# A change to a kernel

A Trainium2 kernel in raw Bass. Each change is traced through the code before it is run; then its result is given, and at the end why.

## The inputs

The reference program's inputs, by name, type and shape:

~~~text
x: float32 [4, 256, 128]
ctx_512: float32 [4, 256, 64]
L0_attn_in_w_cls: float32 [384, 128]
L0_attn_in_b_cls: float32 [384]
L0_attn_out_w_cls: float32 [128, 128]
L0_attn_out_b_cls: float32 [128]
L0_attn_in_w_loc: float32 [384, 128]
L0_attn_in_b_loc: float32 [384]
L0_attn_out_w_loc: float32 [128, 128]
L0_attn_out_b_loc: float32 [128]
L0_xattn_Wk: float32 [128, 128]
L0_xattn_bk: float32 [128]
L0_xattn_Wq: float32 [128, 128]
L0_xattn_bq: float32 [128]
L0_xattn_Wv: float32 [128, 128]
L0_xattn_bv: float32 [128]
L0_xattn_Wck: float32 [64, 128]
L0_xattn_bck: float32 [128]
L0_xattn_Wcq: float32 [128, 128]
L0_xattn_bcq: float32 [128]
L0_xattn_Wcv: float32 [64, 128]
L0_xattn_bcv: float32 [128]
L0_xattn_Wp: float32 [128, 128]
L0_xattn_bp: float32 [128]
L0_ffn_norm_weight: float32 [128]
L0_ffn_router_weight: float32 [16, 128]
L0_ffn_router_bias: float32 [16]
L0_ffn_fc1_weight: float32 [16, 512, 128]
L0_ffn_fc1_bias: float32 [16, 512]
L0_ffn_fc2_weight: float32 [16, 128, 512]
L0_ffn_fc2_bias: float32 [16, 128]
L1_attn_w_ln_z: float32 [128, 128]
L1_attn_b_ln_z: float32 [128]
L1_attn_w_dt: float32 [128, 128]
L1_attn_b_dt: float32 [128]
L1_attn_w_y: float32 [128, 128]
L1_attn_b_y: float32 [128]
L1_attn_w_yact: float32 [128, 128]
L1_attn_b_yact: float32 [128]
L1_attn_h0: float32 [128]
L1_attn_w_fc: float32 [512, 128]
L1_attn_b_fc: float32 [512]
L1_attn_w_fcact: float32 [512, 128]
L1_attn_b_fcact: float32 [512]
L1_attn_w_out: float32 [128, 512]
L1_attn_b_out: float32 [128]
L1_attn_g_sio: float32 [128]
L1_attn_g_ffn: float32 [128]
L1_xattn_Wq: float32 [128, 128]
L1_xattn_bq: float32 [128]
L1_xattn_Wk: float32 [64, 128]
L1_xattn_bk: float32 [128]
L1_xattn_Wv: float32 [64, 128]
L1_xattn_bv: float32 [128]
L1_xattn_Wo: float32 [128, 128]
L1_xattn_bo: float32 [128]
L1_ffn_Wr: float32 [128, 8]
L1_ffn_W1: float32 [8, 128, 192]
L1_ffn_W2: float32 [8, 192, 128]
L1_ffn_W3: float32 [8, 128, 192]
~~~

## The kernel

This version passes the check below. Parts that the changes do not touch are left out, as marked.

~~~python
import concourse.bass as bass
from concourse import mybir
from collections import namedtuple
from contextlib import ExitStack
F32 = mybir.dt.float32
BF16 = mybir.dt.bfloat16
U32 = mybir.dt.uint32
ALU = mybir.AluOpType
ACT = mybir.ActivationFunctionType
AX = mybir.AxisListType
BATCH, SEQ, D = 4, 256, 128
CTX_D = 64
HEADS, HD = 16, 8
WIN = 16
P = 128
TILES = BATCH * SEQ // P
# ... lines 17 to 19 left out
CAP = TOK // E0
PAIRS = E0 // 2
FT = F0 // P
# ... lines 23 to 29 left out
LN_EPS, MOE_EPS, RMS_EPS = 1e-5, 1e-5, 1e-6
# ... lines 31 to 60 left out
    def __init__(self, kind, b, name, qT, kvT, rows, w, cols, vrow, out=None, first=None):
        self.kind, self.b, self.name = kind, b, name
        self.qT, self.kvT, self.rows = qT, kvT, rows
        self.w, self.cols, self.vrow = w, cols, vrow
# ... lines 65 to 69 left out
def memory(nc, ctx):
# ... lines 71 to 76 left out
    m.dve_done, m.dve_count = ctx.enter_context(nc.semaphore("dve_done")), [0]
# ... lines 78 to 80 left out
    m.bank = [ctx.enter_context(nc.psum_tensor(f"bank{i}", [P, 512], F32)) for i in range(8)]
    m.w128 = sb("w128", [P, len(W128), D])
# ... lines 83 to 85 left out
    m.cols = sb("cols", [P, len(COLS)])
# ... lines 87 to 93 left out
    m.w_fc = sb("w_fc", [P, FF])
    m.w_act = sb("w_act", [P, FF])
# ... lines 96 to 104 left out
    m.ident = sb("ident", [P, P])
# ... lines 106 to 119 left out
    m.hid = sb("hid", [P, 2, 512])
    m.rden = sb("rden", [P, QT, HEADS])
    m.y = [sb(f"y{i}", [P, QT, D]) for i in range(2)]
    m.yT = sb("yT", [P, SEQ])
# ... lines 124 to 126 left out
    m.rstd = sb("rstd", [P, TILES])
    m.veps = sb("veps", [P, TILES])
# ... lines 129 to 131 left out
def col(m, name):
    return m.cols[:, COLS.index(name):COLS.index(name) + 1]
# ... lines 134 to 137 left out
def w128(m, name):
    return m.w128[:, W128.index(name), :]
# ... lines 140 to 149 left out
def chain(engine, sem, count=None):
    count = [0] if count is None else count
    def link(ins):
        count[0] += 1
        ins.then_inc(sem, 1)
        engine.wait_ge(sem, count[0])
    return link
class ClassToken:
    def __init__(self, nc, m, dram, ctx):
        self.nc, self.m, self.dram = nc, m, dram
        def sem(n):
            m.stage_sems.append(nc.alloc_semaphore("pre_" + n))
            return m.stage_sems[-1]
# ... lines 163 to 182 left out
    def sync(self, sp, slot):
        m, dram = self.m, self.dram
        if slot == 0:
            sp.dma_start(m.xT[0][:, :], dram["xT"]).then_inc(self.in_x, 16)
            sp.dma_start(m.w128[:, :, :], dram["w128"]).then_inc(self.in_w, 16)
            sp.dma_start(m.cols[:, HEAD_COLS:], dram["cols"][:, HEAD_COLS:]).then_inc(self.in_c, 16)
            by_head = dram["cols"].rearrange("(d g h) c -> g d h c", d=HD, g=2)
            for g in range(2):
                sp.dma_start(m.cols[P // 2 * g:P // 2 * (g + 1), 0:HEAD_COLS], by_head[g, :, :, 0:HEAD_COLS]).then_inc(self.in_c, 16)
# ... lines 192 to 197 left out
        if slot in S_LOADS:
# ... lines 199 to 204 left out
            if i == FC_PARTS:
                sp.dma_start(m.w_fc[:, :], dram["w_fcT"]).then_inc(m.mlp_loaded, 16)
            if i == FC_PARTS + 1:
                sp.dma_start(m.w_act[:, :], dram["w_actT"]).then_inc(m.mlp_loaded, 16)
# ... lines 209 to 259 left out
    def tensor(self, pe, slot):
        m, t, B = self.m, self.nc.tensor, self.m.bank
# ... lines 262 to 265 left out
        if slot == S_CLS[0]:
            t.matmul(B[3][:, 0:BATCH], w128(m, "cls_q"), m.xT[0][:, 0:TOK:SEQ], start=True, stop=True).then_inc(self.s_q, 1)
# ... lines 268 to 270 left out
            for i in range(TILES):
                t.matmul(B[2 + 3 * (i // 4)][:, (i % 4) * D:(i % 4 + 1) * D], m.xT[0][:, i * P:(i + 1) * P],
                         w128(m, "cls_v"), start=True, stop=True).then_inc(self.s_v, 1)
# ... lines 274 to 302 left out
    def scalar(self, act, slot):
        m, s, B = self.m, self.nc.scalar, self.m.bank
        link = chain(act, self.achain, self.act_count)
# ... lines 306 to 308 left out
        if slot == S_CLS[0] + 1:
            act.wait_ge(self.s_q, 1)
            link(s.activation(self.q4[:, :], B[3][:, 0:BATCH], ACT.Identity, bias=scol(m, "cls_q"), scale=SCALE))
            for c in range(2):
                act.wait_ge(self.s_k, c + 1)
                s.activation(self.kc[:, 512 * c:512 * c + 512], B[c][:, :], ACT.Identity,
                             bias=col(m, "cls_k")).then_inc(self.s_ke, 1)
        if slot == S_CLS[1] + 5:
            act.wait_ge(self.s_nm, 1)
            for b in range(BATCH):
                link(s.activation(self.pc[:, b, :], B[3 + b // 2][0:HEADS, (b % 2) * SEQ:(b % 2 + 1) * SEQ], ACT.Exp,
                                  bias=self.negm[:, b:b + 1], accum_out=self.den[:, b:b + 1]))
            s.copy(self.rd[:, :], self.den[:, :]).then_inc(self.s_ex, 1)
    def vector(self, dve, slot):
        m, v, B = self.m, self.nc.vector, self.m.bank
        link = chain(dve, m.dve_done, m.dve_count)
        if slot == 0:
# ... lines 326 to 328 left out
            for name in H128[0:2]:
                v.tensor_copy(half_dim_head(h128(m, name)), dim_half_head(w128(m, name))).then_inc(self.halves, 1)
        if slot == S_CLS[0] + 1:
            for name in H128[2:]:
                v.tensor_copy(half_dim_head(h128(m, name)), dim_half_head(w128(m, name))).then_inc(self.halves, 1)
            dve.wait_ge(self.const, 8)
            dve.wait_ge(self.achain, 2)
            v.tensor_tensor(self.qblk[:, :, :], self.hmask[:, :].unsqueeze(1).broadcast_to([P, BATCH, HEADS]),
                            self.q4[:, :].unsqueeze(2).broadcast_to([P, BATCH, HEADS]), ALU.mult).then_inc(self.s_qe, 1)
            dve.wait_ge(self.in_rows, 16)
            for c in range(2):
                dve.wait_ge(self.s_v, 4 * c + 4)
                v.tensor_tensor(self.vc[:, 4 * c:4 * c + 4, :], B[2 + 3 * c][:, :].rearrange("p (t e) -> p t e", e=D),
                                row(m, "cls_v").unsqueeze(1).broadcast_to([P, 4, D]), ALU.add).then_inc(self.s_ve, 1)
# ... lines 343 to 351 left out
        if slot == S_CLS[1] + 6:
            dve.wait_ge(self.s_ex, 1)
            link(v.reciprocal(self.negm[:, :], self.rd[:, :]))
            v.tensor_tensor(self.pc[:, :, :], self.pc[:, :, :], self.negm[:, :].unsqueeze(2).broadcast_to([HEADS, BATCH, SEQ]),
                            ALU.mult).then_inc(self.s_pn, 1)
# ... lines 357 to 359 left out
        if slot == S_CLS[3] + 1:
            dve.wait_ge(self.m1_full, self.m1_no["cls", 1] + 1)
            v.tensor_tensor(self.cx[:, :, :], B[7][:, 0:BATCH * HEADS].rearrange("p (b h) -> p b h", h=HEADS),
                            self.hmask[:, :].unsqueeze(1).broadcast_to([P, BATCH, HEADS]), ALU.mult).then_inc(self.m1_read, 1)
            dve.wait_ge(self.m1_read, self.m1_no["cls", 1] + 1)
            v.tensor_reduce(self.cc[:, :], self.cx[:, :, :], AX.X, ALU.add).then_inc(self.s_cxe, 1)
        if slot == S_CLS[4] + 1:
            dve.wait_ge(self.m1_full, self.m1_no["cls", 2] + 1)
            v.tensor_tensor(m.cls_z[:, :, :], B[7][0:1, :].rearrange("p (b d) -> p b d", d=D),
                            m.x[0][0:1, 0:TILES:QT, :], ALU.add).then_inc(self.m1_read, 1)
# ... lines 370 to 384 left out
F_GATED = 8
# ... lines 386 to 415 left out
def keep_warm(nc, m, bank, times):
    for _ in range(times):
        nc.tensor.matmul(bank[:, :], m.identb[:, :], m.causal_qk[:, 0:4, :], start=True, stop=True)
# ... lines 419 to 432 left out
def attention_pipeline(nc, m, jobs, tag, max_banks, side=None, then=None, cleared=False, fill=16, dve_first=False, tight=False):
# ... lines 434 to 443 left out
    B = m.bank
# ... lines 445 to 452 left out
    def kept_by(engine, n, heads=HEADS):
# ... lines 454 to 456 left out
    scaled = [n for n in outs if jobs[n].out["xT"] is None]
# ... lines 458 to 465 left out
    with ctx:
        def sem(n):
            m.stage_sems.append(nc.alloc_semaphore(tag + n))
            return m.stage_sems[-1]
# ... lines 470 to 540 left out
        def _(pool):
            g = nc.gpsimd
            two = [P, 2, SEQ]
            def splitting(n, step):
# ... lines 545 to 554 left out
                if step == 1:
                    g.tensor_copy(parts[:, 3:6:2, 0, :], parts[:, 0, 0:1, :].broadcast_to(two)).then_inc(split, 1)
                    g.tensor_copy(parts[:, 1:3, 1, :], parts[:, 0, 1:2, :].broadcast_to(two)).then_inc(split, 1)
# ... lines 558 to 566 left out
                if step == 5 and j.out:
# ... lines 568 to 570 left out
                    g.tensor_tensor(m.xres[:, t, :], j.out["x"][:, t, :],
                                    row(m, j.out["bias"]).unsqueeze(1).broadcast_to([P, QT, D]),
                                    ALU.add).then_inc(res_ready, 1)
# ... lines 574 to 593 left out
            for slot in range(slots):
# ... lines 595 to 606 left out
                if n is not None and jobs[n].out:
# ... lines 608 to 610 left out
                    if n in scaled:
                        scaled_variance(nc, m.veps[:, QT:2 * QT], m.mv[:, 0:QT, 1], MOE_EPS).then_inc(veps_ready, 1)
                    g.tensor_scalar(m.veps[:, 0:QT], m.mv[:, 0:QT, 1], LN_EPS, None, ALU.add).then_inc(veps_ready, 1)
                    pool.wait_ge(veps_ready, i + 1 + sum(k <= n for k in scaled))
# ... lines 615 to 620 left out
        def _(pe):
            t = nc.tensor
            for slot in range(slots):
# ... lines 624 to 742 left out
                for k in range(QT):
                    n, r = inside(slot, S_PV + k)
                    if n is not None and r % 4 == 0:
# ... lines 746 to 762 left out
                        for a, b in zip(cuts, cuts[1:]):
                            for i in range(4):
                                h = 4 * g + i
                                lo = (g // 2) * SEQ
                                ins = t.matmul(PV[n % len(PV)][32 * i:32 * i + 32, lo + a:lo + b],
                                               m.vaug[n % 4][:, k, h, :], m.prob[h % 8][:, o0 + a - q0:o0 + b - q0],
                                               start=(k == 0 and g % 2 == 0), stop=(k == 1 and g % 2 == 1),
                                               skip_group_check=True)
# ... lines 771 to 775 left out
        def _(act):
            s = nc.scalar
            for slot in range(slots):
# ... lines 779 to 781 left out
                if n is not None:
# ... lines 783 to 787 left out
                    s.activation(m.qk32[n % 2][:, SEQ:2 * SEQ], M0[:, SEQ:2 * SEQ], ACT.Identity,
                                 bias=j.cols[1]).then_inc(m0_read, 1)
# ... lines 790 to 796 left out
                if n is not None:
# ... lines 798 to 802 left out
                    s.sem_inc(nmT_in, 1)
                n = late(slot, YT, 1)
                if n is not None and jobs[n].out:
# ... lines 806 to 809 left out
                    s.copy(m.yT[:, :], M0[:, 0:SEQ]).then_inc(m0_read, 1)
                    act.wait_ge(m0_read, m0_no["yt", n] + 1)
                    s.sem_inc(yT_in, 1)
                n = late(slot, X1T, 1)
                if n is not None and n in x1ts:
# ... lines 815 to 818 left out
                    s.sem_inc(x1T_in, 1)
# ... lines 820 to 836 left out
        def _(dve):
            v = nc.vector
            link = chain(dve, m.dve_done, m.dve_count)
            def split_first():
# ... lines 841 to 845 left out
                v.tensor_copy(parts[:, 3:6:2, 0, :], parts[:, 0, 0:1, :].broadcast_to(two)).then_inc(split, 1)
                v.tensor_copy(parts[:, 1:3, 1, :], parts[:, 0, 1:2, :].broadcast_to(two)).then_inc(split, 1)
# ... lines 848 to 856 left out
            for slot in range(slots):
# ... lines 858 to 862 left out
                if n is not None:
# ... lines 864 to 875 left out
                    v.sem_inc(v_in, 1)
# ... lines 877 to 882 left out
                if n is not None:
# ... lines 884 to 898 left out
                    v.sem_inc(y_ready, 1)
                n = late(slot, OUT, 1)
                if n is not None and jobs[n].out:
# ... lines 902 to 906 left out
                    v.tensor_tensor(m.z[:, :, :], M1[:, 0:SEQ].rearrange("p (q d) -> p q d", q=QT),
                                    m.xres[:, ts, :], ALU.add).then_inc(m1_read, 1)
# ... lines 909 to 941 left out
                if n is not None and r < len(jobs[n].units):
# ... lines 943 to 947 left out
                    v.tensor_reduce(m.nmax[n % 2][:, qt, h0:h0 + nh],
                                    MX[c % NMX][:, 0:nh * (k1 - k0)].rearrange("p (h k) -> p h k", h=nh),
                                    AX.X, ALU.max, negate=True).then_inc(max_read, 1)
            if then:
                then.vector_on(dve)
def layer0_attention(nc, m, dram):
    with ExitStack() as ctx:
# ... lines 955 to 958 left out
        for b in range(BATCH):
            j = Job(LOCAL, b, "local", m.xT[0], m.xT[0], P, (h128(m, "loc_q"), h128(m, "loc_k"), w128(m, "loc_v")),
                    (scol(m, "loc_q"), col(m, "loc_k")), row(m, "loc_v"),
                    out=dict(w=w128(m, "loc_o"), bias="loc_o", x=m.x[0], y=m.x[1], xT=m.xT[1], cls=True, wait=None))
            j.out_of = None
            jobs.append(j)
        for b in range(BATCH):
# ... lines 966 to 969 left out
            j = Job(FULL, b, "cross", m.xT[1], m.ctxT, CTX_D, (h128(m, "cross_q"), h64(m, "cross_k"), w64(m, "cross_v")),
                    (scol(m, "cross_q"), col(m, "cross_k")), row(m, "cross_v"), first=True,
                    out=dict(w=w128(m, "self_o"), bias="self_o", x=m.x[1], y=m.x[2], xT=None, cls=False, wait=b + 1))
# ... lines 973 to 976 left out
def layer1_cross(nc, m, router, last_norm, top2):
    jobs = []
    for b in range(BATCH):
        j = Job(FULL, b, "enc", m.xT[1], m.ctxT, CTX_D, (h128(m, "enc_q"), h64(m, "enc_k"), w64(m, "enc_v")),
                (scol(m, "enc_q"), col(m, "enc_k")), row(m, "enc_v"),
                out=dict(w=w128(m, "enc_o"), bias="enc_o", x=m.x[1], y=m.x[2], xT=m.xT[0], cls=False, wait=None))
# ... lines 983 to 986 left out
def expert_choice(nc, m, dram, ctx, rec):
    part = Core()
    sem = lambda n: m.ctx.enter_context(nc.semaphore("moe_" + n))
    sb = lambda n, s, d=F32: ctx.enter_context(nc.sbuf_tensor("moe_" + n, s, d))
    B = m.bank
# ... lines 992 to 996 left out
    xn = a[:, 16384:17408].rearrange("p (t d) -> p t d", t=TILES)
    xnl = bf(17408, 1536).rearrange("p (l t d) -> p l t d", l=3, t=TILES)
    xeT = a[:, 18944:19968]
    xnT = m.xT[0]
# ... lines 1001 to 1020 left out
    gate = sb("gate", [P, TILES, E0])
# ... lines 1022 to 1035 left out
    hid = [m.hid[:, i, :].rearrange("p (a b c) -> p a b c", a=2, c=CAP) for i in range(2)]
# ... lines 1037 to 1051 left out
    x2, x3 = m.x[2], m.x[0]
# ... lines 1053 to 1083 left out
    def gpsimd(pool, slot):
        g = nc.gpsimd
        link = chain(pool, pchain, pool_count)
# ... lines 1087 to 1097 left out
        g.tensor_tensor(pmod[:, :], pmod[:, :], pm64[:, :], ALU.add).then_inc(const, 1)
# ... lines 1099 to 1106 left out
        g.sem_inc(const, 1)
# ... lines 1108 to 1119 left out
    def gpsimd_on(pool):
        g = nc.gpsimd
        link = chain(pool, pchain, pool_count)
# ... lines 1123 to 1132 left out
        for k in range(4):
# ... lines 1134 to 1136 left out
            g.tensor_tensor(m.rms[:, ts], m.veps[:, ts], m.eps[:, 0:1].broadcast_to([P, 2]), ALU.pow).then_inc(rms_ready, 1)
            pool.wait_ge(rms_ready, k + 1)
        rec.gpsimd_on(pool)
    def turned(bank, first, last, done):
        for i in range(first, last):
            ins = nc.tensor.transpose(bank[:, (i - first) * P:(i - first + 1) * P], m.x[1][:, i, :], m.ident[:, :])
        ins.then_inc(done, 1)
# ... lines 1144 to 1147 left out
    def tensor(pe, slot):
        t, M1 = nc.tensor, B[7]
        if slot == S_NORM_COL:
            pe.wait_ge(part.m1_read, part.m1_no["norm_col", 0])
            t.transpose(M1[:, 0:P], row(m, "moe_norm"), m.ident[:, :]).then_inc(part.m1_full, 1)
# ... lines 1153 to 1164 left out
    def tensor_on(pe):
# ... lines 1166 to 1172 left out
        for q in range(QT):
            t.transpose(B[4][:, q * P:(q + 1) * P], logits[:, q * P:(q + 1) * P], m.ident[:, :]).then_inc(lgT_mm, 1)
# ... lines 1175 to 1179 left out
        t.matmul(B[2][:, 1:2], of_expert[:, :], ranks[:, 0, SEQ - 1:SEQ], start=False, stop=True, skip_group_check=True).then_inc(count_mm, 1)
# ... lines 1181 to 1249 left out
    def scalar(act, slot):
# ... lines 1251 to 1259 left out
        for k, (at, sequences) in enumerate(S_ROUTED):
# ... lines 1261 to 1264 left out
    def scalar_on(act):
# ... lines 1266 to 1271 left out
        s.activation(gate[:, :, :], lgT[:, :, :], ACT.Exp).then_inc(ex_in, 1)
# ... lines 1273 to 1275 left out
        for r in range(PAIRS):
# ... lines 1277 to 1279 left out
            s.activation(hact[r % 2][:, :, :, :], hid[r % 2][:, :, :, :], ACT.Gelu).then_inc(h_act, 1)
# ... lines 1281 to 1287 left out
    def vector(dve, slot):
        v = nc.vector
        link = chain(dve, m.dve_done, m.dve_count)
# ... lines 1291 to 1297 left out
        for i, at in enumerate(S_MERGE):
            if slot == at:
                draw(link, three, pooled[:, 0:CAP], three, i)
    def vector_on(dve):
        v = nc.vector
        link = chain(dve, m.dve_done, m.dve_count)
# ... lines 1304 to 1307 left out
        v.sem_inc(gathered, 1)
        for i in range(CAP // 8):
            draw(link, pooled, highest, pooled, i)
            if i == CAP // 16 - 1:
                v.sem_inc(drawn, 1)
# ... lines 1313 to 1315 left out
        for k, op in enumerate((ALU.is_gt, ALU.is_equal)):
            link(v.tensor_scalar(compared[:, k, :], logits, fact[:, 0:1], None, op))
        for k in range(2):
            link(v.tensor_tensor_scan(ranks[:, k, :], ones[:, :], compared[:, k, :], 0.0, ALU.mult, ALU.add))
        v.sem_inc(counted, 1)
        dve.wait_ge(count_mm, 1)
        link(v.tensor_copy(fact[:, 1:3], B[2][:, 0:2]))
        for k in range(2):
            link(v.scalar_tensor_tensor(out=placed[:, k, :], in0=ranks[:, k, :], scalar=fact[:, 1 + k:2 + k], in1=compared[:, k, :],
                                        op0=ALU.add, op1=ALU.mult))
        link(v.tensor_scalar(kept, placed[:, 1, :], float(CAP), None, ALU.is_le))
        link(v.tensor_tensor(kept, kept, placed[:, 1, :], ALU.mult))
        v.tensor_tensor(posb[:, :], placed[:, 0, :], kept, ALU.add).then_inc(pos_ready, 1)
        dve.wait_ge(lgT_mm, QT)
        by_seq = lambda x: x.rearrange("p (q b e) -> p b q e", q=QT, b=BATCH)[:, :, :, 0:E0]
        by_tile = lambda x: x.rearrange("p (b q) e -> p b q e", b=BATCH)
        lt = by_seq(B[4][:, 0:QT * P])
        top = red[:, :].rearrange("p (b q) -> p b q", b=BATCH)
        link(v.tensor_reduce(top, lt, AX.X, ALU.max))
        v.tensor_tensor(by_tile(lgT[:, :, :]), lt, top.unsqueeze(3).broadcast_to([P, BATCH, QT, E0]), ALU.subtract).then_inc(lgT_in, 1)
        dve.wait_ge(posT_mm, QT)
        v.tensor_copy(by_tile(posT[:, :, :]), by_seq(B[5][:, 0:QT * P // 2].bitcast(BF16))).then_inc(posT_in, 1)
        dve.wait_ge(posT_in, 1)
        for i in range(TILES):
            v.tensor_tensor(onehot[:, i, :].rearrange("p (e s) -> p e s", e=E0),
                            iota_s[:, :].unsqueeze(1).broadcast_to([P, E0, CAP]),
                            posT[:, i, :].unsqueeze(2).broadcast_to([P, E0, CAP]), ALU.is_equal).then_inc(oh_ready, 1)
# ... lines 1343 to 1346 left out
        def bias_in(r):
# ... lines 1348 to 1350 left out
            v.tensor_tensor(hid[r % 2][:, :, :, :].rearrange("p o f c -> p (o f) c"),
                            B[r % 2][:, :].rearrange("p (g c) -> p g c", c=CAP),
                            b1[:, 2 * r:2 * r + 2, :].rearrange("p o f -> p (o f)").unsqueeze(2).broadcast_to([P, 2 * FT, CAP]),
                            ALU.add).then_inc(h_in, 1)
        def softmax():
            dve.wait_ge(ex_in, 1)
            link(v.tensor_reduce(red[:, :], gate[:, :, :], AX.X, ALU.add))
            link(v.reciprocal(inv[:, :], red[:, :]))
            link(v.tensor_tensor(gate[:, :, :], gate[:, :, :], inv[:, :].unsqueeze(2).broadcast_to([P, TILES, E0]), ALU.mult))
            link(v.tensor_scalar(pick[:, :, :], posT[:, :, :], 1.0, None, ALU.is_ge))
            link(v.tensor_tensor(gate[:, :, :], gate[:, :, :], pick[:, :, :], ALU.mult))
        def assigned():
            link(v.tensor_reduce(red[:, :], gate[:, :, :], AX.X, ALU.add))
            link(v.tensor_scalar(inv[:, :], red[:, :], 0.0, None, ALU.is_equal))
            link(v.tensor_tensor(red[:, :], red[:, :], inv[:, :], ALU.add))
            link(v.reciprocal(inv[:, :], red[:, :]))
            link(v.tensor_tensor(gate[:, :, :], gate[:, :, :], inv[:, :].unsqueeze(2).broadcast_to([P, TILES, E0]), ALU.mult))
        def gate_terms():
            link(v.tensor_copy(gl[:, :, 0, :], gate[:, :, :]))
            link(v.tensor_tensor(grem[:, :, :], gate[:, :, :], gl[:, :, 0, :], ALU.subtract))
            link(v.tensor_copy(gl[:, :, 1, :], grem[:, :, :]))
            v.tensor_tensor(gl[:, :, 2, :], grem[:, :, :], gl[:, :, 1, :], ALU.subtract).then_inc(gl_ready, 1)
        def slot_gates(r):
            dve.wait_ge(gs_mm, 1)
            for half in range(2):
                e = 2 * r + half
                part = B[6][64 * half:64 * half + 64, r * 3 * E0:(r + 1) * 3 * E0].rearrange("p (l e) -> p l e", l=3)
                ins = v.tensor_reduce(gslot[64 * half:64 * half + 64, r:r + 1], part[:, :, e], AX.X, ALU.add)
            ins.then_inc(gs_in, 1)
        def weighed(c):
# ... lines 1381 to 1383 left out
            link(v.tensor_tensor(part, B[4 + c][:, :].rearrange("p (r d) -> p r d", d=D), b2[:, 4 * c:4 * c + 4, :], ALU.add))
            link(v.tensor_tensor(part, part, gslot[:, 4 * c:4 * c + 4].unsqueeze(2).broadcast_to([P, 4, D]), ALU.mult))
# ... lines 1386 to 1415 left out
            dve.wait_ge(out_mm, 2 * k + 2)
            for i in (2 * k, 2 * k + 1):
                link(v.bn_stats(m.stats[:, i, :], out_rows(i)))
            for i in (2 * k, 2 * k + 1):
                ins = v.bn_aggr(m.mv[:, i, :], m.stats[:, i, :])
            ins.then_inc(var_ready, 1)
        def norm_out(k):
            dve.wait_ge(var_ready, k + 1)
            dve.wait_ge(rms_ready, k + 1)
            for i in (2 * k, 2 * k + 1):
                ins = v.tensor_scalar(m.x[1][:, i, :], out_rows(i), m.mv[:, i, 0:1], m.rms[:, i:i + 1], ALU.subtract, ALU.mult)
            if k % 2:
                ins.then_inc(rec.xn_ready, 1)
        spread_of(0)
        spread_of(1)
        norm_out(0)
        spread_of(2)
        norm_out(1)
        spread_of(3)
        norm_out(2)
        norm_out(3)
        rec.vector_on(dve)
    part.sync, part.gpsimd, part.tensor, part.scalar, part.vector = sync, gpsimd, tensor, scalar, vector
    part.sync_on, part.gpsimd_on, part.tensor_on, part.scalar_on, part.vector_on = sync_on, gpsimd_on, tensor_on, scalar_on, vector_on
    return part
def recurrence(nc, m, dram, ctx):
    part = Core()
    sem = lambda n: m.ctx.enter_context(nc.semaphore("rec_" + n))
    sb = lambda n, s, d=F32: ctx.enter_context(nc.sbuf_tensor("rec_" + n, s, d))
    B = m.bank
    a = m.arena
    x3, xr = m.x[0], m.x[2]
    xnT, xn = m.xT[0], m.x[1]
    zg, fg, og, sg, h, yT = [a[:, 8192 + 1024 * i:9216 + 1024 * i] for i in range(6)]
    hid = [a[:, 14336:16384].rearrange("p (f t) -> p f t", f=FT), a[:, 12288:14336].rearrange("p (f t) -> p f t", f=FT)]
    sq = [m.qk32[i][:, :].rearrange("p (t d) -> p t d", d=D) for i in range(2)]
    sil = [m.hid[:, i, :] for i in range(2)]
    ndt = sb("ndt", [P, 1])
    table = sb("table", [P, 1])
    ms_ready, rs_ready, xn_ready, tr_mm, tr_in = [sem(n) for n in ("ms_ready", "rs_ready", "xn_ready", "tr_mm", "tr_in")]
    p_mm, p_in, sg_in, neg, h_ready, y_mm, y_in, yt_mm = [sem(n) for n in (
        "p_mm", "p_in", "sg_in", "neg", "h_ready", "y_mm", "y_in", "yt_mm")]
    ffn_mm, s_in, hid_in, out_mm, var_ready, rstd_ready, zf = [sem(n) for n in (
# ... lines 1459 to 1469 stand in the diff
        g = nc.gpsimd
        def power(c, done, count):
            g.tensor_tensor(m.rstd[:, tiles(c)], m.veps[:, tiles(c)], m.eps[:, 0:1].broadcast_to([P, 4]), ALU.pow).then_inc(done, 1)
            pool.wait_ge(done, count)
        def rows_back():
            link = chain(pool, factors)
            link(g.tensor_scalar(m.rstd[:, :], m.mv[:, :, 1], LN_EPS, None, ALU.add))
            link(g.tensor_tensor(m.rstd[:, :], m.rstd[:, :], m.eps[:, 0:1].broadcast_to([P, TILES]), ALU.pow))
            link(g.tensor_tensor(m.rstd[:, :], m.rstd[:, :], m.veps[:, :], ALU.mult))
            link(g.tensor_tensor(m.rstd[:, :], m.rstd[:, :], m.rms[:, :], ALU.mult))
            for c in range(2):
                pool.wait_ge(xn_ready, c + 1)
                g.tensor_tensor(x3[:, tiles(c), :], xn[:, tiles(c), :], m.rstd[:, tiles(c)].unsqueeze(2).broadcast_to([P, 4, D]),
                                ALU.mult).then_inc(scaled_in, 1)
            pool.wait_ge(scaled_in, 2)
        rows_back()
        stack_rest(nc, m, rest, 0)
# ... lines 1487 to 1493 stand in the diff
        pool.wait_ge(var_ready, 1)
        power(0, rstd_ready, 1)
    def tensor_on(pe):
        t = nc.tensor
# ... lines 1498 to 1524 stand in the diff
                for f in range(FT):
# ... lines 1526 to 1546 stand in the diff
        unit(4)
        product_first()
        unit(5)
        unit(6)
        unit(7)
        pe.wait_ge(zf, 1)
        for i in range(4):
            ins = t.transpose(B[0][:, i * P:(i + 1) * P], m.x[1][:, i, :], m.ident[:, :])
        ins.then_inc(xt_mm, 1)
    def scalar_on(act):
# ... lines 1557 to 1584 stand in the diff
        for u in range(2, 2 * FT):
            silu(u)
        act.wait_ge(xt_mm, 1)
        s.copy(m.xT[1][:, cols(0)], B[0][:, :]).then_inc(xt_in, 1)
    def vector_on(dve):
        v = nc.vector
# ... lines 1591 to 1607 stand in the diff
        def gate(c):
            dve.wait_ge(sg_in, c + 1)
            link(v.scalar_tensor_tensor(out=sg[:, cols(c)], in0=B[4 + 3 * c][:, :], scalar=col(m, "yact"), in1=sg[:, cols(c)],
                                        op0=ALU.add, op1=ALU.mult))
        def gated(c):
# ... lines 1613 to 1630 stand in the diff
            link(v.tensor_tensor(xr[:, tiles(0), :], xr[:, tiles(0), :], by_tile(B[0][:, :]), ALU.add))
            for i in range(4):
                link(v.bn_stats(m.stats[:, i, :], xr[:, i, :]))
            for i in range(4):
                ins = v.bn_aggr(m.mv[:, i, :], m.stats[:, i, :])
            link(ins)
            v.tensor_scalar(m.veps[:, tiles(0)], m.mv[:, tiles(0), 1], LN_EPS, None, ALU.add).then_inc(var_ready, 1)
        def norm_first():
            dve.wait_ge(rstd_ready, 1)
# ... lines 1640 to 1655 stand in the diff
        hidden(0)
        residual(1)
        for u in range(1, FT + 1):
            hidden(u)
        spread_first()
        hidden(FT + 1)
        norm_first()
        for u in range(FT + 2, 2 * FT):
            hidden(u)
    part.sync_on, part.gpsimd_on, part.tensor_on, part.scalar_on, part.vector_on = sync_on, gpsimd_on, tensor_on, scalar_on, vector_on
    return part
class LastNorm:
    def __init__(self, nc, m, hid):
        self.nc, self.m, self.hid = nc, m, hid
        self.table = m.sb("late_table", [P, 1])
        sem = lambda n: m.ctx.enter_context(nc.semaphore("late_" + n))
        self.uses = [(S_NORMED, "normed", 0)]
        self.var_ready, self.rstd_ready, self.z_ready, self.out_mm, self.exp_in = [sem(n) for n in (
            "var_ready", "rstd_ready", "z_ready", "out_mm", "exp_in")]
    def sync(self, sp, slot):
        pass
    def gpsimd(self, pool, slot):
        m = self.m
        if slot == S_POWER:
            pool.wait_ge(self.var_ready, 1)
            self.nc.gpsimd.tensor_tensor(m.rstd[:, 4:TILES], m.veps[:, 4:TILES], m.eps[:, 0:1].broadcast_to([P, 4]),
                                                                                      ALU.pow).then_inc(self.rstd_ready, 1)
            pool.wait_ge(self.rstd_ready, 1)
            shift = m.rms[:, 4:TILES]
            self.nc.gpsimd.tensor_tensor(shift, m.mv[:, 4:TILES, 0], m.rstd[:, 4:TILES], ALU.mult).then_inc(self.rstd_ready, 1)
            pool.wait_ge(self.rstd_ready, 2)
            self.nc.gpsimd.tensor_scalar(shift, shift, -1.0, None, ALU.mult).then_inc(self.rstd_ready, 1)
            pool.wait_ge(self.rstd_ready, 3)
        if slot == S_NEEDED:
            pool.wait_ge(self.z_ready, 1)
    def tensor(self, pe, slot):
        m = self.m
        if slot == S_PRODUCT:
            for i in range(4):
                for f in range(FT):
                    ins = self.nc.tensor.matmul(m.bank[1][:, i * D:(i + 1) * D], self.hid[:, f, i * P:(i + 1) * P],
                                                m.w_out[:, f, :], start=(f == 0), stop=(f == FT - 1))
            ins.then_inc(self.out_mm, 1)
        if slot == S_MAX:
            pe.wait_ge(self.var_ready, 1)
        if slot == S_NORMED:
            pe.wait_ge(self.m1_read, self.m1_no["normed", 0])
            pe.wait_ge(self.z_ready, 1)
            for i in range(4):
                ins = self.nc.tensor.transpose(m.bank[7][:, i * P:(i + 1) * P], m.x[1][:, 4 + i, :], m.ident[:, :])
# ... lines 1706 to 1708 left out
    def scalar(self, act, slot):
        m = self.m
        if slot == S_SUMMED:
            self.nc.scalar.activation(self.table[:, :], m.eps[:, 0:1], ACT.Exp).then_inc(self.exp_in, 1)
        if slot == S_NORM:
            act.wait_ge(self.rstd_ready, 3)
            for i in range(4, TILES):
                ins = self.nc.scalar.activation(m.x[1][:, i, :], m.x[2][:, i, :], ACT.Identity, bias=m.rms[:, i:i + 1],
                                                scale=m.rstd[:, i:i + 1])
# ... lines 1718 to 1721 left out
    def vector(self, dve, slot):
        m, v = self.m, self.nc.vector
        link = chain(dve, m.dve_done, m.dve_count)
        xr, second = m.x[2], slice(4, TILES)
        if slot == S_SUMMED:
            dve.wait_ge(self.out_mm, 1)
            link(v.tensor_tensor(xr[:, second, :], xr[:, second, :], m.bank[1][:, :].rearrange("p (t d) -> p t d", d=D), ALU.add))
            for i in range(4, TILES):
                link(v.bn_stats(m.stats[:, i, :], xr[:, i, :]))
# ... lines 1731 to 1733 left out
            v.tensor_scalar(m.veps[:, second], m.mv[:, second, 1], LN_EPS, None, ALU.add).then_inc(self.var_ready, 1)
class Router:
    def __init__(self, nc, m, out, ctx):
        self.nc, self.m, self.out = nc, m, out
        sem = lambda n: m.ctx.enter_context(nc.semaphore("top_" + n))
        sb = lambda n, s, d=F32: ctx.enter_context(nc.sbuf_tensor("top_" + n, s, d))
        self.uses = [(slot, "lg", n) for n, slot in enumerate(S_LOGITS)] + [(S_COMB, "comb", 0)]
# ... lines 1741 to 1767 left out
    def gaps(self, link, c):
        v, ts = self.nc.vector, slice(4 * c, 4 * c + 4)
        link(v.tensor_copy(self.idxf[:, ts, :], self.idx[:, ts, 0:2]))
        v.tensor_tensor(self.w[:, ts, :], self.top[:, ts, 0:2], self.top[:, ts, 0:1].broadcast_to([P, 4, 2]),
# ... lines 1772 to 1776 left out
    def weights(self, dve, link, c):
# ... lines 1778 to 1780 left out
        link(v.tensor_reduce(den, w, AX.X, ALU.add))
        link(v.reciprocal(den, den))
        link(v.tensor_tensor(w, w, den.unsqueeze(2).broadcast_to([P, 4, 2]), ALU.mult))
    def combination(self, dve, link, c):
        v, ts = self.nc.vector, slice(4 * c, 4 * c + 4)
        dve.wait_ge(self.iot, 2)
        for k, t in enumerate((self.comb, self.comb2)):
            link(v.tensor_tensor(t[:, ts, :], self.iota_e[:, :].unsqueeze(1).broadcast_to([P, 4, E1]),
                                 self.idxf[:, ts, k:k + 1].broadcast_to([P, 4, E1]), ALU.is_equal))
            link(v.tensor_tensor(t[:, ts, :], t[:, ts, :], self.w[:, ts, k:k + 1].broadcast_to([P, 4, E1]), ALU.mult))
        v.tensor_tensor(self.comb[:, ts, :], self.comb[:, ts, :], self.comb2[:, ts, :], ALU.add).then_inc(self.combined, 1)
    def turn(self, pe, bank, c):
        pe.wait_ge(self.combined, c + 1)
        for i in range(4):
            ins = self.nc.tensor.transpose(bank[0:E1, i * P:(i + 1) * P], self.comb[:, 4 * c + i, :], self.m.ident[:, :])
        return ins
    def turned(self, bank, c):
        return self.nc.scalar.copy(self.combT[:, 512 * c:512 * c + 512], bank[0:E1, :])
# ... lines 1799 to 1832 left out
    def scalar(self, act, slot):
        if slot == S_WEIGHTS + 1:
            self.exponentials(act, 0)
        if slot == S_COMB + 1:
            act.wait_ge(self.m1_full, self.m1_no["comb", 0] + 1)
            self.turned(self.m.bank[7], 0).then_inc(self.m1_read, 1)
            act.wait_ge(self.m1_read, self.m1_no["comb", 0] + 1)
            self.nc.scalar.sem_inc(self.cT_in, 1)
    def vector(self, dve, slot):
        m, v = self.m, self.nc.vector
        link = chain(dve, m.dve_done, m.dve_count)
        for n, first in enumerate(S_LOGITS):
# ... lines 1845 to 1859 left out
class Top2:
    def __init__(self, nc, m, out, router):
        self.nc, self.m, self.out, self.router = nc, m, out, router
        sem = lambda n: m.ctx.enter_context(nc.semaphore("top_" + n))
        B, a = m.bank, m.arena
# ... lines 1865 to 1867 left out
        self.hid = [a[:, 16384 + 512 * i:16896 + 512 * i] for i in range(2)]
        self.sil = [a[:, 17408 + 512 * i:17920 + 512 * i] for i in range(2)]
        self.acc = ([B[4]] * 4, [B[5], B[5], B[6], B[6]])
        self.hg_mm, self.s_in, self.gs_in, self.hid_in, self.cT_mm, self.o_mm, self.pair_mm = [sem(n) for n in (
# ... lines 1872 to 1875 left out
        m, t, B = self.m, self.nc.tensor, self.m.bank
# ... lines 1877 to 1892 left out
    def project(self, pe, u):
        t, m = self.nc.tensor, self.m
        c, f = divmod(u, HT)
        pe.wait_ge(self.hid_in, u + 1)
# ... lines 1897 to 1907 left out
    def silu(self, act, u):
        act.wait_ge(self.hg_mm, u + 1)
        if u >= 2:
            act.wait_ge(self.hid_in, u - 1)
        self.nc.scalar.activation(self.sil[u % 2], self.m.bank[2 * (u % 2)][:, :], ACT.Silu).then_inc(self.s_in, 1)
    def gated(self, dve, u):
        v = self.nc.vector
        c, f = divmod(u, HT)
        dve.wait_ge(self.s_in, u + 1)
        v.tensor_tensor(self.sil[u % 2], self.m.bank[2 * (u % 2) + 1][:, :], self.sil[u % 2], ALU.mult).then_inc(self.gs_in, 1)
        dve.wait_ge(self.gs_in, u + 1)
        if f % 3 == 0:
            dve.wait_ge(self.router.spread[c][f // 3], 64)
        if u >= 2:
            dve.wait_ge(self.o_mm, u - 1)
        v.tensor_tensor(self.hid[u % 2], self.router.weighing[c][:, f, :], self.sil[u % 2], ALU.mult).then_inc(self.hid_in, 1)
# ... lines 1924 to 1962 left out
    def scalar_on(self, act):
        self.router.exponentials(act, 1)
        for u in range(len(S_UNITS) - 1, 2 * HT):
            self.silu(act, u)
            if u == U_TURN:
                act.wait_ge(self.cT_mm, 1)
                self.router.turned(self.m.bank[7], 1).then_inc(self.router.cT_in, 1)
    def vector_on(self, dve):
        m, v = self.m, self.nc.vector
        link = chain(dve, m.dve_done, m.dve_count)
        def spread_of(k):
# ... lines 1974 to 1983 left out
            v.tensor_scalar(m.veps[:, lo:hi], m.mv[:, lo:hi, 1], LN_EPS, None, ALU.add).then_inc(self.var_ready, 1)
# ... lines 1985 to 2011 left out
def kernel(**inputs):
# ... lines 2013 to 2030 left out
    cols = {"loc_q": heads_last(lb[0]), "loc_k": heads_last(lb[1]), "self_q": heads_last(a["L0_xattn_bq"]),
# ... lines 2032 to 2071 left out
~~~

## The check

Each version is built for the chip and then run in the instruction-level simulator with its race detector on. The run must end, and the outputs must be finite and agree with the reference within bounds. A version can fail by a data race, a semaphore race, a deadlock, NaN or inf, wrong values, a read of memory that it has not written, or a refusal by the build. The simulator fills memory that was never written with NaN and refuses most reads of bytes that still belong to an earlier tile. The race detector takes semaphore waits and drains, with what follows from them, as order. Queue order serves between TensorE's matmuls and transposes, except in the row-tile case below; on another engine it does not order a compute instruction's write after an earlier compute instruction's read, whatever the distance. It also counts as data races, when nothing orders them, two engines on one PSUM bank and 32-partition quadrant, reads included; two matmuls from different row tiles of one tiling mode into one bank and quadrant; and two Pool instructions in which different Q7 cores both read or both write the same 16 partitions, the cores being counted from each operand's start partition. A wait on an engine's compute instruction covers its earlier compute instructions. Most reads of SBUF or PSUM bytes last written under another tensor's name are refused, padding included.

## Change 1, to the kernel above

~~~diff
--- before.py
+++ after.py
@@ -1459,11 +1459,16 @@
         "ffn_mm", "s_in", "hid_in", "out_mm", "var_ready", "rstd_ready", "zf")]
     xt_mm, xt_in, rest, ones_in = sem("xt_mm"), sem("xt_in"), sem("rest"), sem("ones_in")
     scaled_in, factors, zeroed = sem("scaled_in"), sem("factors"), sem("zeroed")
+    squared, mean_in, xr_in = sem("squared"), sem("mean_in"), sem("xr_in")
     part.xn_ready, part.hid = xn_ready, hid
     def tiles(c):
         return slice(4 * c, 4 * c + 4)
     def cols(c):
         return slice(512 * c, 512 * c + 512)
+    def sums(c):
+        return B[2 + c]
+    def unit_banks(u):
+        return ((4, 5), (6, 7), (2, 1))[u % 3]
     def sync_on(sp):
         sp.dma_start(m.fcw[:, 0:4608], dram["last"]).then_inc(m.last_loaded, 16)
     def gpsimd_on(pool):
@@ -1487,7 +1492,9 @@
         g.memset(m.arena[:, 16384:20480], 0.0).then_inc(zeroed, 1)
         pool.wait_ge(zeroed, 1)
         for c in range(2):
-            pool.wait_ge(ms_ready, c + 1)
+            pool.wait_ge(squared, c + 1)
+            g.tensor_scalar(m.veps[:, tiles(c)], m.veps[:, tiles(c)], 1.0 / D, RMS_EPS, ALU.mult, ALU.add).then_inc(mean_in, 1)
+            pool.wait_ge(mean_in, c + 1)
             power(c, rs_ready, c + 1)
         stack_rest(nc, m, rest, 1)
         pool.wait_ge(rest, 2)
@@ -1498,27 +1505,29 @@
         def transposed(c, count):
             pe.wait_ge(xn_ready, count)
             for i in range(4):
-                ins = t.transpose(B[c][:, i * P:(i + 1) * P], xn[:, 4 * c + i, :], m.ident[:, :])
+                ins = t.transpose(B[c if count <= 2 else 0][:, i * P:(i + 1) * P], xn[:, 4 * c + i, :], m.ident[:, :])
             ins.then_inc(tr_mm, 1)
-        def projections(c):
-            pe.wait_ge(tr_in, c + 1)
-            for k, name in enumerate(("dt", "lnz", "yact")):
-                t.matmul(B[2 + 3 * c + k][:, :], w128(m, name), xnT[:, cols(c)], start=True, stop=True).then_inc(p_mm, 1)
+        def projection(c, k):
+            t.matmul(B[2 + 3 * c + k][:, :], w128(m, ("dt", "lnz", "yact")[k]), xnT[:, cols(c)], start=True, stop=True).then_inc(p_mm, 1)
+        def carried(c):
+            pe.wait_ge(scaled_in, c + 1)
+            t.matmul(sums(c)[:, :], m.ident[:, :], x3[:, tiles(c), :].rearrange("p t d -> p (t d)"), start=True, stop=False, skip_group_check=True)
         def mixed(c):
             pe.wait_ge(h_ready, 2 * c + 2)
             t.matmul(B[c][:, :], w128(m, "wy"), h[:, cols(c)], start=True, stop=True).then_inc(y_mm, 1)
         def gated_back(c):
             pe.wait_ge(y_in, c + 1)
             for i in range(4):
-                ins = t.transpose(B[c][:, i * P:(i + 1) * P], yT[:, 512 * c + i * P:512 * c + (i + 1) * P], m.ident[:, :])
+                ins = t.matmul(sums(c)[:, i * P:(i + 1) * P], yT[:, 512 * c + i * P:512 * c + (i + 1) * P], m.ident[:, :],
+                               start=False, stop=True, skip_group_check=True)
             ins.then_inc(yt_mm, 1)
         def unit(u):
             c, f = divmod(u, FT)
             if u >= 3:
                 pe.wait_ge(hid_in, u - 2)
-            k = 2 + 2 * (u % 3)
-            t.matmul(B[k][:, :], m.w_fc[:, f * P:(f + 1) * P], xnT[:, cols(c)], start=True, stop=True)
-            t.matmul(B[k + 1][:, :], m.w_act[:, f * P:(f + 1) * P], xnT[:, cols(c)], start=True, stop=True).then_inc(ffn_mm, 1)
+            fc, gate = unit_banks(u)
+            t.matmul(B[fc][:, :], m.w_fc[:, f * P:(f + 1) * P], xnT[:, cols(c)], start=True, stop=True)
+            t.matmul(B[gate][:, :], m.w_act[:, f * P:(f + 1) * P], xnT[:, cols(c)], start=True, stop=True).then_inc(ffn_mm, 1)
         def product_first():
             pe.wait_ge(hid_in, FT)
             for i in range(4):
@@ -1526,21 +1535,29 @@
                     ins = t.matmul(B[0][:, i * D:(i + 1) * D], hid[0][:, f, i * P:(i + 1) * P],
                                    m.w_out[:, f, :], start=(f == 0), stop=(f == FT - 1))
             ins.then_inc(out_mm, 1)
-        for c in range(2):
-            transposed(c, c + 1)
-        for c in range(2):
-            projections(c)
-        for c in range(2):
-            mixed(c)
-        for c in range(2):
-            gated_back(c)
-        keep_warm(nc, m, B[7], F_GATED)
+        transposed(0, 1)
+        pe.wait_ge(tr_in, 1)
+        for k in range(3):
+            projection(0, k)
+        transposed(1, 2)
+        pe.wait_ge(tr_in, 2)
+        projection(1, 0)
+        projection(1, 1)
+        mixed(0)
+        carried(0)
+        gated_back(0)
+        projection(1, 2)
+        carried(1)
+        mixed(1)
+        keep_warm(nc, m, B[4], F_GATED)
+        gated_back(1)
         pe.wait_ge(m.mlp_loaded, 48)
         transposed(0, 3)
         pe.wait_ge(tr_in, 3)
         unit(0)
         unit(1)
         transposed(1, 4)
+        pe.wait_ge(xr_in, 1)
         unit(2)
         unit(3)
         pe.wait_ge(tr_in, 4)
@@ -1557,28 +1574,41 @@
         s = nc.scalar
         def turned(c, g, count):
             act.wait_ge(tr_mm, count)
-            s.activation(xnT[:, cols(c)], B[c][:, :], ACT.Copy, scale=col(m, g)).then_inc(tr_in, 1)
-        def silu(u):
-            act.wait_ge(ffn_mm, u + 1)
-            if u >= 2:
-                act.wait_ge(hid_in, u - 1)
-            s.activation(sil[u % 2], B[3 + 2 * (u % 3)][:, :], ACT.Silu, bias=col(m, f"act{u % FT}")).then_inc(s_in, 1)
-        s.mul(ndt[:, :], col(m, "dt"), -1.0).then_inc(neg, 1)
-        act.wait_ge(neg, 1)
-        s.activation(table[:, :], ndt[:, :], ACT.Sigmoid).then_inc(neg, 1)
-        for c in range(2):
-            turned(c, "g_sio", c + 1)
-        for c in range(2):
+            s.activation(xnT[:, cols(c)], B[c if count <= 2 else 0][:, :], ACT.Copy, scale=col(m, g)).then_inc(tr_in, 1)
+        def gates(c):
             act.wait_ge(p_mm, 3 * c + 1)
             s.activation(og[:, cols(c)], B[2 + 3 * c][:, :], ACT.Sigmoid, bias=ndt[:, :], scale=-1.0)
             s.activation(fg[:, cols(c)], B[2 + 3 * c][:, :], ACT.Sigmoid, bias=col(m, "dt"))
             act.wait_ge(p_mm, 3 * c + 2)
             s.activation(zg[:, cols(c)], B[3 + 3 * c][:, :], ACT.Sigmoid, bias=col(m, "lnz")).then_inc(p_in, 1)
+        def out_gate(c):
             act.wait_ge(p_mm, 3 * c + 3)
             s.activation(sg[:, cols(c)], B[4 + 3 * c][:, :], ACT.Sigmoid, bias=col(m, "yact")).then_inc(sg_in, 1)
+        def squares(c):
+            act.wait_ge(yt_mm, c + 1)
+            for i in range(4):
+                ins = s.activation(sq[c][:, i, :], sums(c)[:, i * P:(i + 1) * P], ACT.Square,
+                                   accum_out=m.veps[:, 4 * c + i:4 * c + i + 1])
+            ins.then_inc(squared, 1)
+        def silu(u):
+            act.wait_ge(ffn_mm, u + 1)
+            if u >= 2:
+                act.wait_ge(hid_in, u - 1)
+            s.activation(sil[u % 2], B[unit_banks(u)[1]][:, :], ACT.Silu, bias=col(m, f"act{u % FT}")).then_inc(s_in, 1)
+        s.mul(ndt[:, :], col(m, "dt"), -1.0).then_inc(neg, 1)
+        act.wait_ge(neg, 1)
+        s.activation(table[:, :], ndt[:, :], ACT.Sigmoid).then_inc(neg, 1)
+        turned(0, "g_sio", 1)
+        gates(0)
+        out_gate(0)
+        turned(1, "g_sio", 2)
+        gates(1)
+        squares(0)
+        out_gate(1)
         act.wait_ge(neg, 2)
         s.activation(table[:, :], ndt[:, :], ACT.Silu).then_inc(neg, 1)
         turned(0, "g_ffn", 3)
+        squares(1)
         silu(0)
         silu(1)
         turned(1, "g_ffn", 4)
@@ -1591,17 +1621,14 @@
         link = chain(dve, m.dve_done, m.dve_count)
         def by_tile(t):
             return t.rearrange("p (t d) -> p t d", d=D)
-        def squares(x, c):
-            link(v.tensor_tensor(sq[c], x[:, tiles(c), :], x[:, tiles(c), :], ALU.mult))
-            link(v.tensor_reduce(m.veps[:, tiles(c)], sq[c], AX.X, ALU.add))
-            v.tensor_scalar(m.veps[:, tiles(c)], m.veps[:, tiles(c)], 1.0 / D, RMS_EPS, ALU.mult, ALU.add).then_inc(ms_ready, 1)
-        def scaled(x, c, count):
-            dve.wait_ge(rs_ready, count)
-            v.tensor_tensor(xn[:, tiles(c), :], x[:, tiles(c), :], m.rstd[:, tiles(c)].unsqueeze(2).broadcast_to([P, 4, D]),
+        def scaled(c):
+            dve.wait_ge(rs_ready, c + 1)
+            v.tensor_tensor(xn[:, tiles(c), :], by_tile(sums(c)[:, :]), m.rstd[:, tiles(c)].unsqueeze(2).broadcast_to([P, 4, D]),
                             ALU.mult).then_inc(xn_ready, 1)
-        def scans(c):
+        def added_gates(c):
             dve.wait_ge(p_in, c + 1)
             link(v.tensor_tensor(fg[:, cols(c)], fg[:, cols(c)], zg[:, cols(c)], ALU.mult))
+        def scans(c):
             for b in range(2 * c, 2 * c + 2):
                 sl = slice(b * SEQ, (b + 1) * SEQ)
                 v.tensor_tensor_scan(h[:, sl], og[:, sl], fg[:, sl], col(m, "h0"), ALU.mult, ALU.add).then_inc(h_ready, 1)
@@ -1613,18 +1640,16 @@
             dve.wait_ge(y_mm, c + 1)
             v.scalar_tensor_tensor(out=yT[:, cols(c)], in0=B[c][:, :], scalar=col(m, "wy"), in1=sg[:, cols(c)],
                                    op0=ALU.add, op1=ALU.mult).then_inc(y_in, 1)
-        def added(c):
+        def doubled(c):
             dve.wait_ge(yt_mm, c + 1)
-            dve.wait_ge(scaled_in, c + 1)
-            link(v.tensor_tensor(xr[:, tiles(c), :], by_tile(B[c][:, :]), x3[:, tiles(c), :], ALU.add))
+            link(v.tensor_tensor(xr[:, tiles(c), :], by_tile(sums(c)[:, :]), x3[:, tiles(c), :], ALU.add))
         def residual(c):
-            link(v.tensor_tensor(xr[:, tiles(c), :], xr[:, tiles(c), :], x3[:, tiles(c), :], ALU.add))
             link(v.tensor_tensor(xr[:, tiles(c), :], xr[:, tiles(c), :],
                                  row(m, "mlp_out").unsqueeze(1).broadcast_to([P, 4, D]), ALU.add))
         def hidden(u):
             c, f = divmod(u, FT)
             dve.wait_ge(s_in, u + 1)
-            v.scalar_tensor_tensor(out=hid[c][:, f, :], in0=B[2 + 2 * (u % 3)][:, :],
+            v.scalar_tensor_tensor(out=hid[c][:, f, :], in0=B[unit_banks(u)[0]][:, :],
                                    scalar=col(m, f"fc{f}"), in1=sil[u % 2], op0=ALU.add, op1=ALU.mult).then_inc(hid_in, 1)
         def spread_first():
             dve.wait_ge(out_mm, 1)
@@ -1640,16 +1665,19 @@
             for i in range(4):
                 link(v.tensor_scalar(m.x[1][:, i, :], xr[:, i, :], m.mv[:, i, 0:1], m.rstd[:, i:i + 1], ALU.subtract, ALU.mult))
             v.sem_inc(zf, 1)
-        for c in range(2):
-            scans(c)
-            gate(c)
-        for c in range(2):
-            gated(c)
-        for c in range(2):
-            added(c)
-            squares(xr, c)
-        for c in range(2):
-            scaled(xr, c, c + 1)
+        added_gates(0)
+        scans(0)
+        gate(0)
+        gated(0)
+        added_gates(1)
+        scans(1)
+        gate(1)
+        gated(1)
+        doubled(0)
+        v.sem_inc(xr_in, 1)
+        scaled(0)
+        doubled(1)
+        scaled(1)
         residual(0)
         dve.wait_ge(zeroed, 1)
         value_ones(nc, m, ones_in)
~~~

### Trace

**Step 1. The hunks in order.**
- Setup: semaphores `squared`, `mean_in`, `xr_in`; `sums(c)` = B[2], B[3]; `unit_banks` gives (4,5), (6,7), (2,1).
- Pool: waits on `squared` instead of `ms_ready`, forms the mean in `m.veps`, increments `mean_in`, then runs `power`.
- PE: late transposes go to B[0]; `projection(c, k)` is issued singly; `carried(c)` puts x3 into `sums(c)`; `gated_back` accumulates there; new bank map; new order; `keep_warm` moves to B[4].
- ACT: `gates`, `out_gate`, and `squares(c)`, which reads `sums(c)` and writes `sq[c]` and `m.veps`; new order.
- DVE: `squares` leaves; `scaled(c)` and `doubled(c)` read `sums(c)`; new order with `v.sem_inc(xr_in, 1)`.

**Step 2. Do the counts close, or is there a deadlock?**
PE issues `projection(0, 0..2)` (p_mm 3), then `projection(1, 0)` and `(1, 1)` (p_mm 5). `gates(1)` waits for 4 and 5. PE then runs `mixed(0)` (h_ready 2), `carried(0)` (scaled_in 1) and `gated_back(0)` (y_in 1). DVE's `gated(0)` needs sg_in 1, which needs p_mm 3; that is met. `squares(0)` needs yt_mm 1, from `gated_back(0)`. `out_gate(1)` needs p_mm 6, from `projection(1, 2)`, which follows. DVE's `gate(1)` needs sg_in 2. `mixed(1)` needs h_ready 4 from `scans(1)`, which needs p_in 2. `xn_ready` reaches 2 from `norm_out`, then 3 and 4 from `scaled`. No cycle appears.

**Step 3. Is the accumulation into B[2] and B[3] sound?**
`carried(0)` uses `start=True` over 512 fp32 columns, so the whole bank's bits are cleared and then set for those columns. The four `gated_back` matmuls use `start=False` and add yT.T times the identity, 128 columns each. The Trainium skill's PSUM page states that a matmul without `first_mm` adds where the bit is set. Nothing else starts a group in that bank in between. The sum is x3 plus y; `doubled` adds x3 again, giving the 2·x3 + y that the removed `added` and `residual` lines formed.

**Step 4. Does `carried` overwrite projections still being read?**
B[2] (og, fg) and B[3] (zg) are read by ACT; `p_in` is on the zg instruction, the last of the three. `added_gates(0)` waits for p_in 1, `scans(0)` follows, and `mixed(0)` waits for h_ready 2. Both banks are free before `carried(0)`.

**Step 5. keep_warm on B[4].**
Its readers are `out_gate(0)` and `gate(0)`. DVE runs `gate(0)` before `gated(0)`, and PE has waited for y_in 1. That orders both.

**Step 6. Unit banks.**
- Unit 0, B[4] and B[5]: the og and fg reads of B[5] precede p_in 2, hence h_ready 4.
- Unit 1, B[6] and B[7]: the zg read precedes h_ready 4. `gate(1)`'s read of B[7] precedes y_in 2, awaited in `gated_back(1)`.
- Unit 2, B[2] and B[1]: PE has xn_ready 3, which covers `doubled(0)` and `scaled(0)`; the latter waited for rs_ready 1, hence squared 1, so `squares(0)` is covered too. B[1] was freed by y_in 2.
- Unit 5 reuses (2,1) after hid_in 3. `LastNorm` writes bank 1 later: `zf` follows `hidden(5)`, which waited for s_in 6.
- B[0]: `transposed(1, 4)` follows tr_in 3, and `product_first` follows tr_in 4.

**Step 7. The Pool and `m.veps`.**
`rows_back` reads `m.veps`; ACT's `squares(0)` overwrites columns 0..3. PE's `carried(0)` waited for scaled_in 1, which covers the earlier Pool reads, and ACT waits for yt_mm 1 from after that. Pool's `tensor_scalar` follows `squared`, and `power` follows `mean_in`. All four columns per c are written by `accum_out` before that.

**Step 8. Two readers of B[2]: `squares(0)` on ACT and `doubled(0)` on DVE.**
Both wait for yt_mm 1, so the question is whether another wait separates them. ACT's order is `squares(0)`, then `out_gate(1)`, which raises sg_in to 2. DVE's order is `gate(1)`, which waits for sg_in 2, then `gated(1)`, then `doubled(0)`. A wait on an ACT instruction covers its earlier ones, so `squares(0)` has ended. `scaled(0)` comes later still. This pair is ordered.

**Step 9. The same pair for c = 1, on B[3].**
ACT runs `turned(0, "g_ffn", 3)`, then `squares(1)`: `act.wait_ge(yt_mm, c + 1)` is yt_mm 2, and the earlier wait is tr_mm 3. DVE runs `scaled(0)`, then `doubled(1)`: `dve.wait_ge(yt_mm, c + 1)`, also yt_mm 2, followed by a read of `sums(1)` = B[3].

Could squares(1) come first? DVE before `doubled(1)` has waited for sg_in 2 and rs_ready 1. Sg_in 2 is raised by `out_gate(1)`, which stands before `squares(1)` on ACT. Only `scaled(1)`, after `doubled(1)`, waits for rs_ready 2 and thus squared 2.

Could doubled(1) come first? tr_mm 3 comes from `transposed(0, 3)`, which waits for xn_ready 3, raised by `scaled(0)`. `doubled(1)` stands after `scaled(0)` on DVE, so it is not covered. `xr_in` is raised after `doubled(0)` and awaited by PE only before unit 2. The Table activation and mlp_loaded bring nothing from `doubled(1)`. Its own `link` signals only DVE.

So ACT and DVE read all four quadrants of B[3] with no order either way. The PSUM page says that a ScalarE read beside a VectorE read of one bank and quadrant collides, and the check counts reads as well.

**Step 10. Early projections.**
`projection(0, k)` now writes B[2], B[3], B[4] after tr_in 1, hence only xn_ready 1, while before it followed xn_ready 2 as well. `norm_out(2)` and `norm_out(3)` may then still read `out_rows(4..7)`. The banks of `out_rows` stand in left-out lines, so this stays open and carries no weight.

**Step 11. Later stage.**
`LastNorm` reads hid with no wait on hid_in, and `xt_in` has no printed waiter. The stage's closing order is in left-out lines; nothing printed shows a new fault there.

**Step 12. Weighing.**
Counts, accumulation and values hold. The fault is the unordered pair `squares(1)` and `doubled(1)` on B[3], present on every schedule as far as semaphore order goes. The c = 0 pair is saved only by sg_in 2, and nothing plays that part for c = 1. The forecast is a data race, a PSUM bank conflict between ACT and DVE reads.

Verdict before the run: it fails with a data race (chance of passing: 7 in 100).

### Result

The version failed with a data race.

~~~text
PsumBankConflict: PSUM bank conflict (core 0): Activation READ(bank3) and the earlier DVE READ(bank3) both use PSUM bank 3, partitions 0-31, and nothing orders them: the earlier instruction is DVE instruction #581 and engine Activation is only synchronized with DVE instructions through #580.
Prior Instruction I-5948 : DVE TensorTensor wait:S[rec_yt_mm]>=2 out=[dt.float32@x2_set+512:[[1024, 128], [1, 512]]] in=[dt.float32@bank3_set:[[512, 128], [1, 512]], dt.float32@x0_set+512:[[1024, 128], [1, 512]]] op=AluOpType.add  update:S[dve_done]++1
Current Instruction I-4755 : ACT Activation wait:S[rec_yt_mm]>=2 out=[dt.float32@qk32_1_set:[[512, 128], [1, 128]], dt.float32@veps_set+4:[[8, 128], [1, 1]]] in=[dt.float32@bank3_set:[[512, 128], [1, 128]], 0, 1, 0] func=ActivationFunctionType.Square 
~~~

## Trying a fix

Step 9 found this fault: Activation I-4755 is the first of the `squares(1)` reads of bank 3, DVE I-5948 (#581) is `doubled(1)`, and both wait only for `rec_yt_mm` 2. The missing order must come from `squared`, awaited by DVE before `sums(c)` is read.

~~~diff
--- before.py
+++ after.py
@@ -1643,4 +1643,5 @@
         def doubled(c):
             dve.wait_ge(yt_mm, c + 1)
+            dve.wait_ge(squared, c + 1)
             link(v.tensor_tensor(xr[:, tiles(c), :], by_tile(sums(c)[:, :]), x3[:, tiles(c), :], ALU.add))
         def residual(c):
~~~

`squared` c + 1 is raised by the last read in `squares(c)`, so `doubled(c)` starts afterwards on either bank. No cycle arises: `squares(1)` needs `tr_mm` 3, which rests on `scaled(0)`, before `doubled(1)`. Counts stay unchanged. The main risk is a hidden fault at the next stage: unit 7 now uses B[6] and B[7], and the waits before their reuse stand in left-out lines. A pass is likelier than not. Chance of passing: 73 in 100.

The patched version passed the check.

The pass confirms the missing order. This is a cure, with a wait that `sg_in` 2 already makes redundant for c = 0; no chip ran it. "must come from `squared`" is too strong: `squares(1)` could instead wait for a semaphore raised by `doubled(1)`, which needs nothing from it. The patch gives up running `doubled(1)` beside the wait for `mlp_loaded` 48 and `turned(0, "g_ffn", 3)`.

## Why change 1 failed

The deciding rule stands in the check and the message: two engines on one bank and quadrant, reads included, need an order. The Trainium skill's PSUM page says the same of the chip: ScalarE-read with VectorE-read raised `PSUM_COLLISION` in every measured execute, and readers mostly got wrong data. On a chip, overlapping reads would be harmed.

In the earlier kernel `added(c)` and `squares(xr, c)` both ran on DVE, so ACT had no such read.

The trace in hindsight. Step 9 decided it, and step 8 holds. Steps 10 and 11 rested on left-out lines (`out_rows`, the stage's close). The pass of the patched version, which leaves those lines alone, settles both doubts for the checker, as it does the counts, bank map and accumulation of steps 2 to 7; it settles nothing about a chip.

To carry over. When work moves from one engine to another and both now read the same PSUM bank and 32-partition quadrant after one producer's semaphore, check each iteration for a wait that orders the two readers; an order found for the first iteration may come from a neighbour that the last one lacks.
